# A change to a kernel

A Trainium2 kernel in Tile for eight cores. Each change is traced through the code before it is run; then its result is given, and at the end why.

## The inputs

From the reference program:

~~~python
kernel_name = 'mk_conv_attn_hybrid_d2_conv_nchw512_r4_565495'
~~~

The reference program's inputs, by name, type and shape, before any split over the cores:

~~~text
x: bfloat16 [8, 128, 16, 16]
L0_conv_wq: bfloat16 [64, 128]
L0_conv_bq: bfloat16 [64]
L0_conv_wk: bfloat16 [64, 128]
L0_conv_bk: bfloat16 [64]
L0_conv_wv: bfloat16 [128, 128]
L0_conv_wkm: bfloat16 [1, 128]
L0_conv_bkm: bfloat16 [1]
L0_conv_gamma: bfloat16 [1]
L1_attn_q_w: bfloat16 [128, 128]
L1_attn_q_b: bfloat16 [128]
L1_attn_k_w: bfloat16 [128, 128]
L1_attn_k_b: bfloat16 [128]
L1_attn_v_w: bfloat16 [128, 128]
L1_attn_v_b: bfloat16 [128]
L1_attn_out_w: bfloat16 [128, 128]
L1_attn_out_b: bfloat16 [128]
L1_ffn_router_w: bfloat16 [128, 8]
L1_ffn_w1: bfloat16 [8, 128, 256]
L1_ffn_w2: bfloat16 [8, 256, 128]
L1_ffn_w3: bfloat16 [8, 128, 256]
~~~

## The kernel

This version passes the check below.

~~~python
import math
from concourse import bass, mybir
from concourse.libnrt import (
    PhysicalAddress,
    get_dma_mask_from_physical,
    logical_to_physical_core_id,
)
BF = mybir.dt.bfloat16
F32 = mybir.dt.float32
ALU = mybir.AluOpType
ACT = mybir.ActivationFunctionType
AX = mybir.AxisListType
def input_shard_spec():
    return {}
def kernel(tc, ins, outs):
    nc = tc.nc
    out = outs[0]
    x = ins["x"].rearrange("b c h w -> c b (h w)")
    with (
        tc.tile_pool(name="const", bufs=1) as cp,
        tc.tile_pool(name="work", bufs=1) as wp,
        tc.tile_pool(name="psc", bufs=4, space=bass.MemoryType.PSUM) as pc,
        tc.tile_pool(name="psm", bufs=3, space=bass.MemoryType.PSUM) as pm,
        tc.tile_pool(name="psy", bufs=1, space=bass.MemoryType.PSUM) as py,
    ):
        def cbank(dt=F32):
            return pc.tile([128, 512 if dt == F32 else 1024], dt, tag="c", name="c")
        def mbank():
            return pm.tile([128, 512], F32, tag="m", name="m")
        def wt(shape, dt, name):
            return wp.tile(shape, dt, name=name)
        def load(eng, name, shape, src, dt=BF):
            t = cp.tile(shape, dt, name=name)
            eng.dma_start(out=t[:], in_=src)
            return t
        pid = nc.vector.partition_id()
        nc.scalar.preload_act_table_set("natural_log_exp_and_others")
        xh = [cp.tile([128, 4, 256], BF, name=f"xh{i}") for i in range(2)]
        wq = load(nc.sync, "wq", [64, 128], ins["L0_conv_wq"][:, :])
        wk = load(nc.scalar, "wk", [64, 128], ins["L0_conv_wk"][:, :])
        nc.gpsimd.dma_start(out=xh[0][:], in_=x[:, 0:4, :])
        nc.sync.dma_start(out=xh[1][:], in_=x[:, 4:8, :])
        bq = load(nc.scalar, "bq", [64, 1], ins["L0_conv_bq"].rearrange("(p o) -> p o", o=1))
        wkm = load(nc.scalar, "wkm", [128, 1], ins["L0_conv_wkm"].rearrange("o c -> c o"))
        wv = load(nc.sync, "wv", [128, 128], ins["L0_conv_wv"][:, :])
        gam = load(nc.sync, "gam", [128, 1], ins["L0_conv_gamma"][:].partition_broadcast(128))
        ident = cp.tile([128, 128], BF, name="ident")
        nc.vector.memset(ident[:], 1.0)
        nc.gpsimd.affine_select(out=ident[:], in_=ident[:], compare_op=ALU.is_equal, fill=0.0,
                                base=0, pattern=[[-1, 128]], channel_multiplier=1)
        aw, ab = {}, {}
        for n in ("q", "k", "v", "out"):
            aw[n] = load(nc.sync, f"{n}_w", [128, 128], ins[f"L1_attn_{n}_w"][:, :])
        for n in ("q", "k", "v"):
            ab[n] = load(nc.gpsimd, f"{n}_b", [128, 1], ins[f"L1_attn_{n}_b"].rearrange("(p o) -> p o", o=1))
        ob = load(nc.gpsimd, "out_b", [1, 128], ins["L1_attn_out_b"].rearrange("(o p) -> o p", o=1))
        rw = load(nc.gpsimd, "rw", [128, 8], ins["L1_ffn_router_w"][:, :])
        w1 = load(nc.sync, "w1", [128, 8, 256], ins["L1_ffn_w1"].rearrange("e d f -> d e f"))
        w3 = load(nc.sync, "w3", [128, 8, 256], ins["L1_ffn_w3"].rearrange("e d f -> d e f"))
        w2 = load(nc.sync, "w2", [128, 8, 2, 128], ins["L1_ffn_w2"].rearrange("e (p j) d -> p e j d", j=2))
        every = [cp.tile([128, 8, 128], BF, name=f"every{i}") for i in range(2)]
        for i in range(2):
            nc.vector.memset(every[i][:], 0.0)
        with tc.collective(replica_groups=[list(range(8))], shared_outs=[every[0][:], every[1][:]], sems=2) as cc:
            blk = cp.tile([128, 128], BF, name="blk")
            nc.vector.memset(blk[:], 1.0)
            b3 = blk[:].rearrange("p (h d) -> p h d", d=16)
            nc.gpsimd.affine_select(out=b3, in_=b3, compare_op=ALU.is_ge, fill=0.0, base=0,
                                    pattern=[[-16, 8], [0, 16]], channel_multiplier=1)
            nc.gpsimd.affine_select(out=b3, in_=b3, compare_op=ALU.is_ge, fill=0.0, base=15,
                                    pattern=[[16, 8], [0, 16]], channel_multiplier=-1)
            wd = cp.tile([128, 8, 128], BF, name="wd")
            for d in range(8):
                nc.gpsimd.tensor_scalar(wd[:, d, :], blk[:], math.cos(math.pi / 16 * d), 1.0, ALU.mult, ALU.mult)
            identh = cp.tile([128, 128], BF, name="identh")
            nc.gpsimd.tensor_scalar(identh[:], ident[:], 0.5, 1.0, ALU.mult, ALU.mult)
            identf = cp.tile([128, 128], F32, name="identf")
            nc.gpsimd.tensor_copy(identf[:], ident[:])
            ones = cp.tile([1, 128], BF, name="ones")
            nc.vector.memset(ones[:], 1.0)
            eps5 = cp.tile([128, 1], F32, name="eps5")
            nc.vector.memset(eps5[:], 1e-5)
            mhalf = cp.tile([128, 1], F32, name="mhalf")
            nc.vector.memset(mhalf[:], -0.5)
            kpad = cp.tile([128, 352], BF, name="kpad")
            vpad = cp.tile([128, 352], BF, name="vpad")
            nc.vector.memset(kpad[:, 0:96], 0.0)
            nc.vector.memset(vpad[:, 0:96], 0.0)
            mt_ps = cbank()
            nc.tensor.matmul(mt_ps[:, 0:128], lhsT=wq[:], rhs=wk[:], start=True, stop=True)
            nc.tensor.matmul(mt_ps[:, 128:129], lhsT=wk[:], rhs=bq[:], start=True, stop=True)
            mt = cp.tile([128, 128], BF, name="mt")
            nc.vector.tensor_scalar_mul(mt[:], mt_ps[:, 0:128], 0.125)
            u = cp.tile([128, 1], F32, name="u")
            nc.vector.scalar_tensor_tensor(u[:], mt_ps[:, 128:129], 0.125, wkm[:], ALU.mult, ALU.add)
            gamf = cp.tile([128, 1], F32, name="gamf")
            nc.vector.tensor_copy(gamf[:], gam[:])
            wvT = cp.tile([128, 128], BF, name="wvT")
            awT = cp.tile([128, 4, 128], BF, name="awT")
            abf = cp.tile([128, 3], F32, name="abf")
            rwf = cp.tile([128, 8], F32, name="rwf")
            def prep_wv():
                ps = cbank(BF)
                nc.tensor.transpose(ps[:, 0:128], wv[:], ident[:])
                nc.vector.tensor_scalar_mul(wvT[:], ps[:, 0:128], gamf[:])
            def prep_attn():
                ps = cbank(BF)
                for i, n in enumerate(("q", "k", "v", "out")):
                    nc.tensor.transpose(ps[:, i * 128:(i + 1) * 128], aw[n][:], ident[:])
                nc.scalar.copy(awT[:].rearrange("p a b -> p (a b)"), ps[:, 0:512])
                for i, n in enumerate(("q", "k", "v")):
                    nc.gpsimd.tensor_copy(abf[:, i:i + 1], ab[n][:])
                nc.gpsimd.tensor_copy(rwf[:], rw[:])
            def rstd_act(var, tag):
                ln = wt([128, 1], F32, f"ln{tag}")
                r = wt([128, 1], F32, f"rstd{tag}")
                nc.scalar.activation(ln[:], var, ACT.Ln, bias=eps5[:])
                nc.scalar.activation(r[:], ln[:], ACT.Exp, scale=-0.5)
                return r
            def rstd_pool(var, tag):
                ve = wt([128, 1], F32, f"ve{tag}")
                r = wt([128, 1], F32, f"rstd{tag}")
                nc.vector.tensor_scalar_add(ve[:], var, 1e-5)
                nc.gpsimd.tensor_tensor(r[:], ve[:], mhalf[:], ALU.pow)
                return r
            def stats(src, tag):
                st = wt([128, 6], F32, f"st{tag}")
                mv = wt([128, 2], F32, f"mv{tag}")
                nc.vector.bn_stats(st[:], src)
                nc.vector.bn_aggr(mv[:], st[:])
                return mv
            X1, X2, X2T, CMB = {}, {}, {}, {}
            def l0(h):
                xs = xh[h]
                xo = wt([128, 4, 32], BF, f"xo{h}")
                nc.vector.tensor_copy(xo[:], xs[:, :, bass.ds(pid * 32, 32)])
                xof = xo[:].rearrange("p b m -> p (b m)")
                g_ps = cbank()
                nc.tensor.matmul(g_ps[:, 0:128], lhsT=mt[:], rhs=xof, start=True, stop=True)
                g = wt([128, 128], BF, f"g{h}")
                nc.vector.tensor_scalar_add(g[:], g_ps[:, 0:128], u[:])
                sim = cbank()
                for j in range(4):
                    nc.tensor.matmul(sim[32 * j:32 * j + 32, 0:256], lhsT=g[:, j * 32:(j + 1) * 32], rhs=xs[:, j, :],
                                     start=True, stop=True)
                nmax = wt([128, 1], F32, f"nmax{h}")
                nc.vector.tensor_reduce(nmax[:], sim[:, 0:256], axis=AX.X, op=ALU.max, negate=True)
                P = wt([128, 256], BF, f"P{h}")
                ssum = wt([128, 1], F32, f"ssum{h}")
                nc.scalar.activation(P[:], sim[:, 0:256], ACT.Exp, bias=nmax[:], accum_out=ssum[:])
                rs = wt([128, 1], F32, f"rs{h}")
                nc.vector.reciprocal(rs[:], ssum[:])
                if h == 0:
                    prep_wv()
                vT = wt([128, 4, 2, 128], BF, f"vT{h}")
                for p in range(2):
                    v_ps = cbank()
                    for i in range(4):
                        j, hh = divmod(p * 4 + i, 2)
                        nc.tensor.matmul(v_ps[:, i * 128:(i + 1) * 128], lhsT=xs[:, j, hh * 128:(hh + 1) * 128],
                                         rhs=wvT[:], start=True, stop=True)
                    dst = vT[:, 2 * p:2 * p + 2, :, :].rearrange("p a h o -> p (a h o)")
                    if p:
                        nc.vector.tensor_copy(dst, v_ps[:])
                    else:
                        nc.scalar.copy(dst, v_ps[:])
                xT_ps = cbank(BF)
                nc.tensor.transpose(xT_ps[:, 0:128], xof, ident[:])
                xT = wt([128, 128], BF, f"xT{h}")
                nc.scalar.copy(xT[:], xT_ps[:, 0:128])
                pt_ps = cbank(BF)
                for i in range(2):
                    nc.tensor.transpose(pt_ps[:, i * 128:(i + 1) * 128], P[:, i * 128:(i + 1) * 128], ident[:])
                PT = wt([128, 2, 128], BF, f"PT{h}")
                nc.vector.tensor_copy(PT[:].rearrange("p a b -> p (a b)"), pt_ps[:, 0:256])
                av = cbank()
                for j in range(4):
                    for i in range(2):
                        nc.tensor.matmul(av[32 * j:32 * j + 32, 0:128], lhsT=PT[:, i, 32 * j:32 * j + 32],
                                         rhs=vT[:, j, i, :], start=(i == 0), stop=(i == 1))
                x1 = wt([128, 128], F32, f"x1{h}")
                nc.vector.scalar_tensor_tensor(x1[:], av[:, 0:128], rs[:], xT[:], ALU.mult, ALU.add)
                X1[h] = x1
            def attn(h):
                x1 = X1[h]
                mv = stats(x1[:], f"a{h}")
                r = rstd_act(mv[:, 1:2], f"a{h}")
                xn = wt([128, 128], BF, f"xn{h}")
                nc.vector.tensor_scalar(xn[:], x1[:], mv[:, 0:1], r[:], ALU.subtract, ALU.mult)
                t_ps = cbank(BF)
                nc.tensor.transpose(t_ps[:, 0:128], xn[:], ident[:])
                lT = wt([128, 128], BF, f"lT{h}")
                nc.vector.tensor_copy(lT[:], t_ps[:, 0:128])
                if h == 0:
                    prep_attn()
                o = 96 + 128 * h
                q = wt([128, 128], BF, f"q{h}")
                ps = cbank()
                for i in range(3):
                    nc.tensor.matmul(ps[:, i * 128:(i + 1) * 128], lhsT=awT[:, i, :], rhs=lT[:], start=True, stop=True)
                nc.vector.tensor_scalar(q[:], ps[:, 0:128], abf[:, 0:1], 0.0, ALU.add, ALU.max)
                nc.scalar.activation(kpad[:, o:o + 128], ps[:, 128:256], ACT.Relu, bias=abf[:, 1:2])
                nc.scalar.activation(vpad[:, o:o + 128], ps[:, 256:384], ACT.Identity, bias=abf[:, 2:3])
                nd = 4 if h == 0 else 8
                def win(t, r0, n):
                    a = t[:, 32 * r0:32 * r0 + 128]
                    return bass.AP(a.tensor, a.offset, [a.ap[0], [32, n], [1, 128]])
                prod = wt([128, nd, 128], BF, f"prod{h}")
                T = wt([128, nd, 128], BF, f"T{h}")
                qb = q[:].unsqueeze(1).to_broadcast([128, 4, 128])
                for r0 in range(0, nd, 4):
                    nc.vector.tensor_tensor(prod[:, r0:r0 + 4, :], qb, win(kpad, r0, 4), ALU.mult)
                small = cbank()
                for r in range(nd):
                    d = nd - 1 - r
                    nc.tensor.matmul(small[:, 0:8], lhsT=prod[:, r, :], rhs=wd[:, d, ::16], start=(r == 0), stop=(r == nd - 1))
                rd = wt([128, 8], F32, f"rd{h}")
                nc.vector.tensor_scalar_max(rd[:], small[:, 0:8], 1e-6)
                nc.vector.reciprocal(rd[:], rd[:])
                rx = wt([128, 128], F32, f"rx{h}")
                nc.gpsimd.tensor_copy(rx[:].rearrange("p (a b) -> p a b", b=16),
                                      rd[:].unsqueeze(2).to_broadcast([128, 8, 16]))
                rb_ps = cbank()
                nc.tensor.matmul(rb_ps[:, 0:128], lhsT=rx[:], rhs=identf[:],
                                 start=True, stop=True)
                rb = wt([128, 128], F32, f"rb{h}")
                nc.scalar.copy(rb[:], rb_ps[:, 0:128])
                for r0 in range(0, nd, 4):
                    s_ps = cbank()
                    for i in range(4):
                        nc.tensor.matmul(s_ps[:, i * 128:(i + 1) * 128], lhsT=wd[:, nd - 1 - r0 - i, :], rhs=prod[:, r0 + i, :],
                                         start=True, stop=True)
                    nc.vector.tensor_tensor(T[:, r0:r0 + 4, :], s_ps[:].rearrange("p (a b) -> p a b", b=128), win(vpad, r0, 4),
                                            ALU.mult)
                num = cbank()
                for r in range(nd):
                    nc.tensor.matmul(num[:, 0:128], lhsT=ident[:], rhs=T[:, r, :], start=(r == 0), stop=(r == nd - 1))
                att = wt([128, 128], BF, f"att{h}")
                nc.vector.tensor_tensor(att[:], num[:, 0:128], rb[:], ALU.mult)
                ao = cbank()
                nc.tensor.matmul(ao[:, 0:128], lhsT=ones[:], rhs=ob[:], start=True, stop=False)
                nc.tensor.matmul(ao[:, 0:128], lhsT=att[:], rhs=awT[:, 3, :], start=False, stop=True)
                x2 = wt([128, 128], F32, f"x2{h}")
                nc.vector.tensor_tensor(x2[:], ao[:, 0:128], x1[:], ALU.add)
                X2[h] = x2
            def router(h):
                x2 = X2[h]
                mv = stats(x2[:], f"b{h}")
                r = rstd_act(mv[:, 1:2], f"b{h}") if h == 0 else rstd_pool(mv[:, 1:2], f"b{h}")
                xn = wt([128, 128], F32, f"yn{h}")
                nc.vector.tensor_scalar(xn[:], x2[:], mv[:, 0:1], r[:], ALU.subtract, ALU.mult)
                t_ps = cbank()
                nc.tensor.transpose(t_ps[:, 0:128], xn[:], identf[:])
                x2T = wt([128, 128], BF, f"x2T{h}")
                nc.vector.tensor_copy(x2T[:], t_ps[:, 0:128])
                x2Tf = wt([128, 128], F32, f"x2Tf{h}")
                nc.vector.tensor_copy(x2Tf[:], t_ps[:, 0:128])
                X2T[h] = x2T
                lg = cbank()
                nc.tensor.matmul(lg[:, 0:8], lhsT=x2Tf[:], rhs=rwf[:], start=True, stop=True)
                m8 = wt([128, 8], F32, f"m8{h}")
                nc.vector.max(m8[:], lg[:, 0:8])
                nb = wt([128, 1], F32, f"nb{h}")
                nc.vector.tensor_scalar(nb[:], m8[:, 0:1], m8[:, 1:2], -0.5, ALU.add, ALU.mult)
                th = wt([128, 8], F32, f"th{h}")
                nc.scalar.activation(th[:], lg[:, 0:8], ACT.Tanh, bias=nb[:])
                mk = wt([128, 8], F32, f"mk{h}")
                nc.vector.tensor_scalar(mk[:], lg[:, 0:8], m8[:, 1:2], None, ALU.is_ge)
                cmb = wt([128, 8], BF, f"cmb{h}")
                nc.vector.scalar_tensor_tensor(cmb[:], th[:], 1.0, mk[:], ALU.add, ALU.mult)
                CMB[h] = cmb
            Y, XS, MINE = {}, {}, {}
            def combine(h, half):
                if half == 0:
                    XS[h] = wt([128, 8, 128], BF, f"xs{h}")
                cb = mbank()
                for i in range(4):
                    e = half * 4 + i
                    nc.tensor.matmul(cb[:, i * 128:(i + 1) * 128], lhsT=CMB[h][:, e:e + 1].to_broadcast([128, 128]),
                                     rhs=identh[:], start=True, stop=True)
                x2b = X2T[h][:].unsqueeze(1).to_broadcast([128, 4, 128])
                dst = XS[h][:, half * 4:half * 4 + 4, :]
                if half == 0:
                    nc.vector.tensor_tensor(dst, cb[:].rearrange("p (a b) -> p a b", b=128), x2b, ALU.mult)
                else:
                    cs = wt([128, 4, 128], BF, f"cs{h}")
                    nc.scalar.copy(cs[:].rearrange("p a b -> p (a b)"), cb[:])
                    nc.gpsimd.tensor_tensor(dst, cs[:], x2b, ALU.mult)
            def moe_pair(h, p):
                if p == 0:
                    Y[h] = py.tile([128, 512], F32, tag="y", name="y")
                y = Y[h]
                gp = mbank()
                for i in range(2):
                    for j in range(2):
                        nc.tensor.matmul(gp[:, (2 * i + j) * 128:(2 * i + j + 1) * 128], lhsT=w1[:, 2 * p + i, j::2],
                                         rhs=X2T[h][:], start=True, stop=True)
                sg = wt([128, 512], BF, f"sg{h}{p}")
                nc.scalar.activation(sg[:], gp[:], ACT.Silu)
                if p in (0, 1):
                    combine(h, p)
                up = mbank()
                for i in range(2):
                    for j in range(2):
                        nc.tensor.matmul(up[:, (2 * i + j) * 128:(2 * i + j + 1) * 128], lhsT=w3[:, 2 * p + i, j::2],
                                         rhs=XS[h][:, 2 * p + i, :], start=True, stop=True)
                hb = wt([128, 512], BF, f"hb{h}{p}")
                nc.vector.tensor_tensor(hb[:], up[:], sg[:], ALU.mult)
                if p == 0:
                    nc.tensor.matmul(y[:, 0:128], lhsT=X2[h][:], rhs=identf[:], start=True, stop=False)
                for i in range(2):
                    for j in range(2):
                        nc.tensor.matmul(y[:, 0:128], lhsT=w2[:, 2 * p + i, j, :],
                                         rhs=hb[:, (2 * i + j) * 128:(2 * i + j + 1) * 128],
                                         start=False, stop=(p == 3 and i == 1 and j == 1))
            def finish(h):
                MINE[h] = wt([128, 128], BF, f"mine{h}")
                nc.vector.tensor_copy(MINE[h][:], Y[h][:, 0:128])
            def gather(h):
                recv = cc.sems[h]
                for arm in tc.SwitchCoreId([mybir.EngineType.Pool]):
                    rank = arm.logical % 8
                    base = arm.logical - rank
                    def phys(r):
                        return logical_to_physical_core_id(base + r, arm.node_id_4)
                    if rank == 0:
                        cc.wait_entry_barrier(synchronizes=[every[h][:]])
                        n = sum(bin(get_dma_mask_from_physical(phys(r), phys(0))).count("1") for r in range(1, 8))
                        cc.wait_inc(recv, n, acquire=[every[h][:]])
                    else:
                        pa = PhysicalAddress.from_phys(phys(0), node_id=arm.node_id_4)
                        cc.remote_dma(every[h][:, rank, :], MINE[h][:], remote_sem=recv, pid=pa.pnc, routing_id=pa.rid,
                                      dma_engine_mask=get_dma_mask_from_physical(arm.pa.phys, pa.phys))
            od = out.rearrange("b c h w -> c b (h w)")
            def store(h, engs):
                fin = wt([128, 4, 256], BF, f"fin{h}")
                f4 = fin[:].rearrange("p b (r m) -> p b r m", r=8)
                nc.gpsimd.tensor_copy(f4[:, :, 0, :], MINE[h][:].rearrange("p (b m) -> p b m", b=4))
                ev = every[h][:].rearrange("p r (b m) -> p b r m", b=4)
                n = len(engs)
                for i, (ce, de) in enumerate(engs):
                    sl = slice(i * 4 // n, (i + 1) * 4 // n)
                    for b in range(sl.start, sl.stop):
                        cpf = ce.copy if ce is nc.scalar else ce.tensor_copy
                        cpf(f4[:, b, 1:8, :], ev[:, b, 1:8, :])
                    de.dma_start(out=od[:, 4 * h + sl.start:4 * h + sl.stop, :], in_=fin[:, sl, :])
            l0(0)
            attn(0)
            router(0)
            nc.scalar.preload_act_table_set("silu_and_others")
            l0(1)
            attn(1)
            router(1)
            for p in range(4):
                moe_pair(0, p)
            finish(0)
            moe_pair(1, 0)
            moe_pair(1, 1)
            gather(0)
            store(0, [(nc.gpsimd, nc.sync)])
            moe_pair(1, 2)
            moe_pair(1, 3)
            finish(1)
            gather(1)
            store(1, [(nc.vector, nc.sync), (nc.scalar, nc.scalar)])
~~~

## The check

Each version is built for the chip and then run in the instruction-level simulator with its race detector on. The run must end, and the outputs must be finite and agree with the reference within bounds. A version can fail by a data race, a semaphore race, a deadlock, NaN or inf, wrong values, a read of memory that it has not written, or a refusal by the build. The simulator fills memory that was never written with NaN and refuses most reads of bytes that still belong to an earlier tile. Tile gives a tile its slot at its first write; tiles of one tag take their slots in the order in which the code first writes them, while other ready work may be reordered; a deadlock over slots is found when the kernel is built.

## Change 1, to the kernel above

~~~diff
--- before.py
+++ after.py
@@ -19,14 +19,15 @@
     with (
         tc.tile_pool(name="const", bufs=1) as cp,
         tc.tile_pool(name="work", bufs=1) as wp,
-        tc.tile_pool(name="psc", bufs=4, space=bass.MemoryType.PSUM) as pc,
+        tc.tile_pool(name="psa", bufs=2, space=bass.MemoryType.PSUM) as pa_,
+        tc.tile_pool(name="psb", bufs=2, space=bass.MemoryType.PSUM) as pb_,
         tc.tile_pool(name="psm", bufs=3, space=bass.MemoryType.PSUM) as pm,
         tc.tile_pool(name="psy", bufs=1, space=bass.MemoryType.PSUM) as py,
     ):
-        def cbank(dt=F32):
-            return pc.tile([128, 512 if dt == F32 else 1024], dt, tag="c", name="c")
-        def mbank():
-            return pm.tile([128, 512], F32, tag="m", name="m")
+        def cbank(h, dt=F32):
+            return (pa_, pb_)[h].tile([128, 512 if dt == F32 else 1024], dt, tag=f"c{h}", name=f"c{h}")
+        def mbank(dt=F32):
+            return pm.tile([128, 512 if dt == F32 else 1024], dt, tag="m", name="m")
         def wt(shape, dt, name):
             return wp.tile(shape, dt, name=name)
         def load(eng, name, shape, src, dt=BF):
@@ -34,16 +35,16 @@
             eng.dma_start(out=t[:], in_=src)
             return t
         pid = nc.vector.partition_id()
-        nc.scalar.preload_act_table_set("natural_log_exp_and_others")
+        nc.scalar.preload_act_table_set("exp_and_others")
         xh = [cp.tile([128, 4, 256], BF, name=f"xh{i}") for i in range(2)]
-        wq = load(nc.sync, "wq", [64, 128], ins["L0_conv_wq"][:, :])
+        nc.sync.dma_start(out=xh[0][:], in_=x[:, 0:4, :])
         wk = load(nc.scalar, "wk", [64, 128], ins["L0_conv_wk"][:, :])
-        nc.gpsimd.dma_start(out=xh[0][:], in_=x[:, 0:4, :])
+        wq = load(nc.scalar, "wq", [64, 128], ins["L0_conv_wq"][:, :])
+        bq = load(nc.gpsimd, "bq", [64, 1], ins["L0_conv_bq"].rearrange("(p o) -> p o", o=1))
+        wkm = load(nc.gpsimd, "wkm", [128, 1], ins["L0_conv_wkm"].rearrange("o c -> c o"))
+        gam = load(nc.gpsimd, "gam", [128, 1], ins["L0_conv_gamma"][:].partition_broadcast(128))
         nc.sync.dma_start(out=xh[1][:], in_=x[:, 4:8, :])
-        bq = load(nc.scalar, "bq", [64, 1], ins["L0_conv_bq"].rearrange("(p o) -> p o", o=1))
-        wkm = load(nc.scalar, "wkm", [128, 1], ins["L0_conv_wkm"].rearrange("o c -> c o"))
         wv = load(nc.sync, "wv", [128, 128], ins["L0_conv_wv"][:, :])
-        gam = load(nc.sync, "gam", [128, 1], ins["L0_conv_gamma"][:].partition_broadcast(128))
         ident = cp.tile([128, 128], BF, name="ident")
         nc.vector.memset(ident[:], 1.0)
         nc.gpsimd.affine_select(out=ident[:], in_=ident[:], compare_op=ALU.is_equal, fill=0.0,
@@ -54,13 +55,11 @@
         for n in ("q", "k", "v"):
             ab[n] = load(nc.gpsimd, f"{n}_b", [128, 1], ins[f"L1_attn_{n}_b"].rearrange("(p o) -> p o", o=1))
         ob = load(nc.gpsimd, "out_b", [1, 128], ins["L1_attn_out_b"].rearrange("(o p) -> o p", o=1))
-        rw = load(nc.gpsimd, "rw", [128, 8], ins["L1_ffn_router_w"][:, :])
+        rw = load(nc.sync, "rw", [128, 8], ins["L1_ffn_router_w"][:, :])
         w1 = load(nc.sync, "w1", [128, 8, 256], ins["L1_ffn_w1"].rearrange("e d f -> d e f"))
         w3 = load(nc.sync, "w3", [128, 8, 256], ins["L1_ffn_w3"].rearrange("e d f -> d e f"))
         w2 = load(nc.sync, "w2", [128, 8, 2, 128], ins["L1_ffn_w2"].rearrange("e (p j) d -> p e j d", j=2))
         every = [cp.tile([128, 8, 128], BF, name=f"every{i}") for i in range(2)]
-        for i in range(2):
-            nc.vector.memset(every[i][:], 0.0)
         with tc.collective(replica_groups=[list(range(8))], shared_outs=[every[0][:], every[1][:]], sems=2) as cc:
             blk = cp.tile([128, 128], BF, name="blk")
             nc.vector.memset(blk[:], 1.0)
@@ -78,15 +77,13 @@
             nc.gpsimd.tensor_copy(identf[:], ident[:])
             ones = cp.tile([1, 128], BF, name="ones")
             nc.vector.memset(ones[:], 1.0)
-            eps5 = cp.tile([128, 1], F32, name="eps5")
-            nc.vector.memset(eps5[:], 1e-5)
             mhalf = cp.tile([128, 1], F32, name="mhalf")
             nc.vector.memset(mhalf[:], -0.5)
             kpad = cp.tile([128, 352], BF, name="kpad")
             vpad = cp.tile([128, 352], BF, name="vpad")
             nc.vector.memset(kpad[:, 0:96], 0.0)
             nc.vector.memset(vpad[:, 0:96], 0.0)
-            mt_ps = cbank()
+            mt_ps = mbank()
             nc.tensor.matmul(mt_ps[:, 0:128], lhsT=wq[:], rhs=wk[:], start=True, stop=True)
             nc.tensor.matmul(mt_ps[:, 128:129], lhsT=wk[:], rhs=bq[:], start=True, stop=True)
             mt = cp.tile([128, 128], BF, name="mt")
@@ -100,26 +97,20 @@
             abf = cp.tile([128, 3], F32, name="abf")
             rwf = cp.tile([128, 8], F32, name="rwf")
             def prep_wv():
-                ps = cbank(BF)
+                ps = mbank(BF)
                 nc.tensor.transpose(ps[:, 0:128], wv[:], ident[:])
                 nc.vector.tensor_scalar_mul(wvT[:], ps[:, 0:128], gamf[:])
             def prep_attn():
-                ps = cbank(BF)
+                ps = mbank(BF)
                 for i, n in enumerate(("q", "k", "v", "out")):
                     nc.tensor.transpose(ps[:, i * 128:(i + 1) * 128], aw[n][:], ident[:])
                 nc.scalar.copy(awT[:].rearrange("p a b -> p (a b)"), ps[:, 0:512])
                 for i, n in enumerate(("q", "k", "v")):
                     nc.gpsimd.tensor_copy(abf[:, i:i + 1], ab[n][:])
                 nc.gpsimd.tensor_copy(rwf[:], rw[:])
-            def rstd_act(var, tag):
-                ln = wt([128, 1], F32, f"ln{tag}")
+            def rstd(var, tag):
                 r = wt([128, 1], F32, f"rstd{tag}")
-                nc.scalar.activation(ln[:], var, ACT.Ln, bias=eps5[:])
-                nc.scalar.activation(r[:], ln[:], ACT.Exp, scale=-0.5)
-                return r
-            def rstd_pool(var, tag):
                 ve = wt([128, 1], F32, f"ve{tag}")
-                r = wt([128, 1], F32, f"rstd{tag}")
                 nc.vector.tensor_scalar_add(ve[:], var, 1e-5)
                 nc.gpsimd.tensor_tensor(r[:], ve[:], mhalf[:], ALU.pow)
                 return r
@@ -135,11 +126,11 @@
                 xo = wt([128, 4, 32], BF, f"xo{h}")
                 nc.vector.tensor_copy(xo[:], xs[:, :, bass.ds(pid * 32, 32)])
                 xof = xo[:].rearrange("p b m -> p (b m)")
-                g_ps = cbank()
+                g_ps = cbank(h)
                 nc.tensor.matmul(g_ps[:, 0:128], lhsT=mt[:], rhs=xof, start=True, stop=True)
                 g = wt([128, 128], BF, f"g{h}")
                 nc.vector.tensor_scalar_add(g[:], g_ps[:, 0:128], u[:])
-                sim = cbank()
+                sim = cbank(h)
                 for j in range(4):
                     nc.tensor.matmul(sim[32 * j:32 * j + 32, 0:256], lhsT=g[:, j * 32:(j + 1) * 32], rhs=xs[:, j, :],
                                      start=True, stop=True)
@@ -148,13 +139,16 @@
                 P = wt([128, 256], BF, f"P{h}")
                 ssum = wt([128, 1], F32, f"ssum{h}")
                 nc.scalar.activation(P[:], sim[:, 0:256], ACT.Exp, bias=nmax[:], accum_out=ssum[:])
+                if h == 1:
+                    dummy = wt([128, 1], F32, "dummy")
+                    nc.scalar.activation(dummy[:], ssum[:], ACT.Silu)
                 rs = wt([128, 1], F32, f"rs{h}")
                 nc.vector.reciprocal(rs[:], ssum[:])
                 if h == 0:
                     prep_wv()
                 vT = wt([128, 4, 2, 128], BF, f"vT{h}")
                 for p in range(2):
-                    v_ps = cbank()
+                    v_ps = mbank()
                     for i in range(4):
                         j, hh = divmod(p * 4 + i, 2)
                         nc.tensor.matmul(v_ps[:, i * 128:(i + 1) * 128], lhsT=xs[:, j, hh * 128:(hh + 1) * 128],
@@ -164,16 +158,16 @@
                         nc.vector.tensor_copy(dst, v_ps[:])
                     else:
                         nc.scalar.copy(dst, v_ps[:])
-                xT_ps = cbank(BF)
+                xT_ps = mbank(BF)
                 nc.tensor.transpose(xT_ps[:, 0:128], xof, ident[:])
                 xT = wt([128, 128], BF, f"xT{h}")
                 nc.scalar.copy(xT[:], xT_ps[:, 0:128])
-                pt_ps = cbank(BF)
+                pt_ps = cbank(h, BF)
                 for i in range(2):
                     nc.tensor.transpose(pt_ps[:, i * 128:(i + 1) * 128], P[:, i * 128:(i + 1) * 128], ident[:])
                 PT = wt([128, 2, 128], BF, f"PT{h}")
                 nc.vector.tensor_copy(PT[:].rearrange("p a b -> p (a b)"), pt_ps[:, 0:256])
-                av = cbank()
+                av = cbank(h)
                 for j in range(4):
                     for i in range(2):
                         nc.tensor.matmul(av[32 * j:32 * j + 32, 0:128], lhsT=PT[:, i, 32 * j:32 * j + 32],
@@ -184,10 +178,10 @@
             def attn(h):
                 x1 = X1[h]
                 mv = stats(x1[:], f"a{h}")
-                r = rstd_act(mv[:, 1:2], f"a{h}")
+                r = rstd(mv[:, 1:2], f"a{h}")
                 xn = wt([128, 128], BF, f"xn{h}")
                 nc.vector.tensor_scalar(xn[:], x1[:], mv[:, 0:1], r[:], ALU.subtract, ALU.mult)
-                t_ps = cbank(BF)
+                t_ps = cbank(h, BF)
                 nc.tensor.transpose(t_ps[:, 0:128], xn[:], ident[:])
                 lT = wt([128, 128], BF, f"lT{h}")
                 nc.vector.tensor_copy(lT[:], t_ps[:, 0:128])
@@ -195,7 +189,7 @@
                     prep_attn()
                 o = 96 + 128 * h
                 q = wt([128, 128], BF, f"q{h}")
-                ps = cbank()
+                ps = cbank(h)
                 for i in range(3):
                     nc.tensor.matmul(ps[:, i * 128:(i + 1) * 128], lhsT=awT[:, i, :], rhs=lT[:], start=True, stop=True)
                 nc.vector.tensor_scalar(q[:], ps[:, 0:128], abf[:, 0:1], 0.0, ALU.add, ALU.max)
@@ -210,7 +204,7 @@
                 qb = q[:].unsqueeze(1).to_broadcast([128, 4, 128])
                 for r0 in range(0, nd, 4):
                     nc.vector.tensor_tensor(prod[:, r0:r0 + 4, :], qb, win(kpad, r0, 4), ALU.mult)
-                small = cbank()
+                small = cbank(h)
                 for r in range(nd):
                     d = nd - 1 - r
                     nc.tensor.matmul(small[:, 0:8], lhsT=prod[:, r, :], rhs=wd[:, d, ::16], start=(r == 0), stop=(r == nd - 1))
@@ -220,24 +214,24 @@
                 rx = wt([128, 128], F32, f"rx{h}")
                 nc.gpsimd.tensor_copy(rx[:].rearrange("p (a b) -> p a b", b=16),
                                       rd[:].unsqueeze(2).to_broadcast([128, 8, 16]))
-                rb_ps = cbank()
+                rb_ps = cbank(h)
                 nc.tensor.matmul(rb_ps[:, 0:128], lhsT=rx[:], rhs=identf[:],
                                  start=True, stop=True)
                 rb = wt([128, 128], F32, f"rb{h}")
                 nc.scalar.copy(rb[:], rb_ps[:, 0:128])
                 for r0 in range(0, nd, 4):
-                    s_ps = cbank()
+                    s_ps = cbank(h)
                     for i in range(4):
                         nc.tensor.matmul(s_ps[:, i * 128:(i + 1) * 128], lhsT=wd[:, nd - 1 - r0 - i, :], rhs=prod[:, r0 + i, :],
                                          start=True, stop=True)
                     nc.vector.tensor_tensor(T[:, r0:r0 + 4, :], s_ps[:].rearrange("p (a b) -> p a b", b=128), win(vpad, r0, 4),
                                             ALU.mult)
-                num = cbank()
+                num = cbank(h)
                 for r in range(nd):
                     nc.tensor.matmul(num[:, 0:128], lhsT=ident[:], rhs=T[:, r, :], start=(r == 0), stop=(r == nd - 1))
                 att = wt([128, 128], BF, f"att{h}")
                 nc.vector.tensor_tensor(att[:], num[:, 0:128], rb[:], ALU.mult)
-                ao = cbank()
+                ao = cbank(h)
                 nc.tensor.matmul(ao[:, 0:128], lhsT=ones[:], rhs=ob[:], start=True, stop=False)
                 nc.tensor.matmul(ao[:, 0:128], lhsT=att[:], rhs=awT[:, 3, :], start=False, stop=True)
                 x2 = wt([128, 128], F32, f"x2{h}")
@@ -246,17 +240,17 @@
             def router(h):
                 x2 = X2[h]
                 mv = stats(x2[:], f"b{h}")
-                r = rstd_act(mv[:, 1:2], f"b{h}") if h == 0 else rstd_pool(mv[:, 1:2], f"b{h}")
+                r = rstd(mv[:, 1:2], f"b{h}")
                 xn = wt([128, 128], F32, f"yn{h}")
                 nc.vector.tensor_scalar(xn[:], x2[:], mv[:, 0:1], r[:], ALU.subtract, ALU.mult)
-                t_ps = cbank()
+                t_ps = cbank(h)
                 nc.tensor.transpose(t_ps[:, 0:128], xn[:], identf[:])
                 x2T = wt([128, 128], BF, f"x2T{h}")
                 nc.vector.tensor_copy(x2T[:], t_ps[:, 0:128])
                 x2Tf = wt([128, 128], F32, f"x2Tf{h}")
                 nc.vector.tensor_copy(x2Tf[:], t_ps[:, 0:128])
                 X2T[h] = x2T
-                lg = cbank()
+                lg = cbank(h)
                 nc.tensor.matmul(lg[:, 0:8], lhsT=x2Tf[:], rhs=rwf[:], start=True, stop=True)
                 m8 = wt([128, 8], F32, f"m8{h}")
                 nc.vector.max(m8[:], lg[:, 0:8])
@@ -345,10 +339,9 @@
                         cpf(f4[:, b, 1:8, :], ev[:, b, 1:8, :])
                     de.dma_start(out=od[:, 4 * h + sl.start:4 * h + sl.stop, :], in_=fin[:, sl, :])
             l0(0)
+            l0(1)
             attn(0)
             router(0)
-            nc.scalar.preload_act_table_set("silu_and_others")
-            l0(1)
             attn(1)
             router(1)
             for p in range(4):
~~~

### Trace

1. The diff, hunk by hunk.
 - Pools: `psc` (4 bufs, tag "c") becomes `psa` and `psb` (2 bufs each, tags "c0", "c1"); `psm` stays 3 and `psy` 1. `cbank` takes `h`; `mbank` takes a dtype.
 - Loads: `exp_and_others` is preloaded; `xh[0]` moves to sync, `wq` to scalar, `bq`, `wkm`, `gam` to gpsimd, `rw` to sync.
 - The memset of `every[0]` and `every[1]` is removed.
 - `eps5`, its memset and `rstd_act` are removed; `rstd` is the pool variant under a new name.
 - `mt_ps`, `prep_wv`, `prep_attn`, `v_ps`, `xT_ps` use `mbank`; the other PSUM tiles in `l0`, `attn` and `router` use `cbank(h)`.
 - `dummy` Silu activation is added in `l0(1)`.
 - Order becomes l0(0), l0(1), attn(0), router(0), attn(1), router(1); the silu preload is removed.

2. PSUM space. 2 + 2 + 3 + 1 = 8 banks; before, 4 + 3 + 1 = 8. A bank is 2 KiB per partition. [128, 512] F32 is 2048 bytes, and [128, 1024] BF is 2048 bytes. The total is 16 KiB, exactly PSUM. It closes.

3. Slots of tag "c0", two bufs, in first-write order: g_ps, sim, pt_ps, av, t_ps, ps, small, rb_ps, s_ps, num, ao, t_ps, lg. Can any tile need a third slot while two earlier ones are live?
 - sim's matmul reads g, made from g_ps; g_ps is then free. pt_ps takes g_ps's slot. av takes sim's slot, and sim's last readers are `tensor_reduce` and the Exp activation, both before P is complete and transposed.
 - t_ps follows pt_ps (read into PT). ps follows av (read into x1). small follows t_ps (read into lT). rb_ps can take the slot of ps or of small: the readers of ps are q, kpad, vpad, none of which needs rb_ps.
 - s_ps needs small released, whose reader is `tensor_scalar_max`. num can take the slot of rb_ps, whose reader is `nc.scalar.copy(rb[:], ...)`, or of s_ps, whose reader is the T multiplication.
 - For h=1 two s_ps tiles occur: the first follows small, the second follows rb_ps, num follows the first s_ps. Its readers are the T multiplications.
 - ao follows s_ps or the second s_ps, then t_ps follows num, lg follows ao. Each reader depends only on earlier tiles. No cycle on c0 or c1.

4. Slots of tag "m", three bufs, in code order: mt_ps, [l0(0)] wv ps, v_ps, v_ps, xT_ps, [l0(1)] v_ps, v_ps, xT_ps, [attn(0)] prep_attn ps, then gp, cb, up, gp, cb, up, gp, up and so on.
 - wv's ps is read into wvT; v_ps reads wvT. The second v_ps takes mt_ps's slot, read by mt and u. xT_ps takes wv ps's slot. Readers are plain evacuations that need no later "m" tile.
 - In moe_pair: gp is read into sg; cb is read into XS or cs; up is read into hb. cb precedes up in writing order, and `up` reads XS. For p=0, `combine(h, 0)` covers experts 0-3; p=2 reads experts 4-7, filled at p=1. The sequence is unchanged.
 - Could attn(1) tiles wait on an "m" tile that waits on attn(1)? attn(1) and router(1) use only "c1", apart from awT made in attn(0). The waits all point back. No cycle.

5. Two accumulation groups in a bank: `small`, `num`, `av` and `ao` each hold one group per bank region. `av` has four column tiles in distinct quadrants, each start then stop. `mt_ps` has two start=True matmuls at columns 0:128 (partitions 0-127) and 128:129; neither accumulates further, so clearing bits loses nothing. The Trainium skill's PSUM page says first_mm clears bits, not data. It closes.

6. Dtype: `ps = mbank(BF)` gives [128, 1024] BF; transposes of BF `wv` and `aw` write a BF tile at even unit-step runs of 128. `xT_ps` likewise. The f32 `t_ps = cbank(h)` in router has F32 input and identf. Mixed dtypes under tag "m" share a slot sized to the maximum, and both are 2048 bytes. It closes.

7. Loads: every moved DMA is a plain copy into the same tile. Does any gpsimd DMA cast, or HWDGE one cast? Tiles are BF as before, while inputs may be what `setup_float32` draws. Earlier, `wq`, `wk`, `xh[1]`, `wv`, `w1` were sync or scalar loads into BF tiles, so those sources must be BF. `xh[0]` moved from gpsimd to sync: its source is x, the same tensor `xh[1]` loads on sync, so no cast. `rw` moved from gpsimd to sync: if `L1_ffn_router_w` were float32 the gpsimd DMA would have cast, and a cast is SWDGE only. The printed code loads `ab`, `ob`, `rw` only from gpsimd. The name "setup_float32" raises this for all, yet x and weights on sync prove BF for those; `bq`, `wkm`, `gam` were on HWDGE as BF too. A single float32 router weight would be odd among inputs that include bf16 biases and scales. A residual risk.

8. The removed memset of `every`. Who writes these bytes before a read? On rank 0, `cc.remote_dma(every[h][:, rank, :], ...)` from ranks 1 to 7 fills slots 1..7. Slot 0 is never written; `store` reads `ev[:, b, 1:8, :]` only and takes slot 0 from MINE. So on rank 0 all bytes read are written by arrival. On ranks 1 to 7 nobody writes `every`: the remote writes target phys(0) only. But `store` is outside `tc.SwitchCoreId`, so each core executes `cpf(f4[:, b, 1:8, :], ev[:, b, 1:8, :])`.

9. What happens on core 3, for example? Its `every[0]` has no memset, no local writer, and no arriving DMA. `nc.gpsimd.tensor_copy` reads bytes of slots 1..7 that nothing wrote; the simulator fills them with NaN. `fin` then holds NaN and the DMA writes it to that core's `out`. Is the read excused by anything? The memset was the only initialiser on these ranks; `shared_outs=[every[0][:], every[1][:]]` in `tc.collective` names the tiles as remote destinations, and the printed lines show no fill there. The `wait_entry_barrier(synchronizes=...)` and `wait_inc(..., acquire=...)` stand in the rank-0 arm, and acquire marks a landing, without local data on other ranks.

10. Could the builder itself object to a tile without a local first write? Tile gives a slot at the first write; `shared_outs` at the collective's entry, or the acquire in `gather`, could count as that write. That is not visible. On either reading, the non-zero ranks read bytes never written. How it is reported: a read of unwritten memory, or NaN in a copy. The read comes before any output comparison, and the check names it as its own failure.

11. The `dummy` Silu: scalar reads `ssum` F32 [128,1], written by the Exp accumulator before; writes its own tile, never read. ssum is at least 1, so Silu is finite. No hazard; later `ACT.Tanh` and Exp work need their sets, and the skill says the back end places a load before each activation needing one. `rstd` with `pow` on gpsimd reads SBUF `ve` and `mhalf`; variance plus 1e-5 is positive. `eps5` has no remaining reader.

12. Reordering: l0(1) before attn(0) needs wvT, made in l0(0) by `prep_wv`. kpad columns 96:224 are written in attn(0) before attn(1)'s windows read them. Order closes.

13. Weighing. The slot, bank and order changes close. The removed memset leaves slots 1..7 of `every` unwritten on ranks 1 to 7, while `store` still reads them on every core, on every schedule. The forecast is a failure as a read of never-written memory; NaN in the output is the alternative label for the same read, and a pass would require that only rank 0's read is judged.

Verdict before the run: it reads memory that it has not written, or goes out of bounds (chance of passing: 20 in 100).

### Result

The version read memory that it had not written, or went out of bounds.

~~~text
concourse.bass_interp.WorkerFailure: Worker process crashed during simulation: 3 (exit code 1), 7 (exit code 1)
Worker 3 raised RuntimeError: Attempt to read data for sbuf tensor every0_158 (id: 27) accessed memory that's uninitialized
(The other workers' errors are in this exception's `raised`, and on stderr.)
~~~

## Trying a fix

Steps 8 and 9 found this fault. The message names worker 3 and `every0_158`, the tile `every[0]`: core 2 has no local writer and no arriving DMA, yet `store` copies its slots 1 to 7. A repair must initialise both `every` tiles before the collective; the removed memset does so.

~~~diff
--- before.py
+++ after.py
@@ -61,4 +61,6 @@
         w2 = load(nc.sync, "w2", [128, 8, 2, 128], ins["L1_ffn_w2"].rearrange("e (p j) d -> p e j d", j=2))
         every = [cp.tile([128, 8, 128], BF, name=f"every{i}") for i in range(2)]
+        for i in range(2):
+            nc.vector.memset(every[i][:], 0.0)
         with tc.collective(replica_groups=[list(range(8))], shared_outs=[every[0][:], every[1][:]], sems=2) as cc:
             blk = cp.tile([128, 128], BF, name="blk")
~~~

The two memsets write every byte that `store` reads on cores 1 to 7, and on core 0 they precede the collective and its entry barrier, as in the passing kernel. No space is added. What remains is what the first fault may have hidden, such as a race or wrong values after the new order; the dtype of `rw` on the sync queue and a possible slot deadlock the build would already have reported. The build passed, so these weigh little. Chance of passing: 90 in 100.

The patched version passed the check.

The run confirms that the cleared tiles pass, along with the order and the moved loads, `rw` included; it was not run on a chip. The patch cures the fault by giving up one part of the change, the dropped memset. "must initialise both" is too strong: `store` could copy slots 1 to 7 on rank 0 alone, if the other ranks filled those columns of `fin` some other way, because the output DMA reads all of `fin` on every core. "every byte that `store` reads" leaves out `MINE[h]`, which `finish` writes.

## Why change 1 failed

A copy's read of SBUF bytes that nothing wrote is refused; the rule stands in the check and in the message. Before the change, `nc.vector.memset(every[i][:], 0.0)` protected the copies on ranks 1 to 7.

The memset defines the bytes but gives those ranks no gathered data; their `out` still holds zeros in those columns. On a chip, without it, the copies would move leftover bytes there. Rank 0's result is complete either way. Whether anyone consumes the other cores' `out` is not printed, so harm on a chip stays unclear.

The trace in hindsight. The forecast was right, and steps 8 and 9 decided it. Details in steps 4, 9 and 11 are false, and they do not bear on the forecast. Step 9 lets `fin` fill with NaN and reach `out`, but the read itself is refused first. Step 4 has `p=2` read experts 4-7, but `2 * p + i` gives experts 4 and 5 there, and 6 and 7 at `p=3`. Step 11 speaks of Exp work after the `dummy` Silu, but with `rstd_act` gone the code has no `ACT.Exp` after it. Step 10 left open how the read is reported; the message settles it as a read of uninitialized memory, met before any comparison of outputs. Step 7 left the dtype of `rw` as a risk; the patched version keeps that load on `nc.sync` and passes, so the check accepts it.

To carry over. When a change removes the initial fill of a buffer that remote cores write, list for each rank who writes every byte that rank later reads; if the gather targets one rank but the copy out runs on all, and the buffer has no other local writer, the fill was the other ranks' only writer.
